# A change to a kernel

A Trainium2 kernel in raw Bass. Each change is traced through the code before it is run; then its result is given, and at the end why.

## The inputs

From the reference program:

~~~python
kernel_name = 'mk_xattn_ffn_d1_seqx_r4_3c2c3c'
~~~

The reference program's inputs, by name, type and shape:

~~~text
x: float32 [16, 256, 256]
ctx_1024: float32 [16, 256, 256]
L0_xattn_ifgate_w: float32 [16, 768]
L0_xattn_ifgate_b: float32 [16]
L0_xattn_outnorm_w: float32 [256]
L0_ffn_w1_w: float32 [1024, 256]
L0_ffn_w1_s: float32 [1024]
L0_ffn_w2_w: float32 [1024, 256]
L0_ffn_w2_s: float32 [1024]
L0_ffn_h1_w: float32 [1024, 1024]
L0_ffn_h1_s: float32 [1024]
L0_ffn_h2_w: float32 [1024, 1024]
L0_ffn_h2_s: float32 [1024]
L0_ffn_w3_w: float32 [256, 1024]
L0_ffn_w3_s: float32 [256]
~~~

## The kernel

This version passes the check below. Parts that the changes do not touch are left out, as marked.

~~~python
from contextlib import ExitStack
import numpy as np
import concourse.bass as bass
from concourse import mybir
ALU = mybir.AluOpType
ACT = mybir.ActivationFunctionType
AX = mybir.AxisListType
F32 = mybir.dt.float32
F32R = mybir.dt.float32r
BF16 = mybir.dt.bfloat16
I32 = mybir.dt.int32
P = 128
BATCH, SEQ, DIM = 16, 256, 256
HEADS, DH = 8, 32
HID = 1024
TILES = SEQ // P
CH = DIM // P
KH = HID // P
ROWGRP = P // DH
DV = DH + 1
CAP = 15.0
SCORE_SCALE = float(1.0 / np.sqrt(DH))
BACKEND_EPS, RMS_EPS, LN_EPS = 5e-05, 1e-06, 1e-05
MASKED = 1e30
RSQRT_SEED = 0x5F3759DF
W = 2
PAIRS = BATCH // W
NT = W * SEQ
Q = W * TILES
BH = W * HEADS
UNIT = 1024
# ... lines 32 to 36 left out
UNITS = UNIT_W3 + KH * DIM // UNIT
COLS = UNITS * UNIT
LOADS = ((0, 2), (0, 2), (1, 2), (1, 2), (1, 1), (1, 3), (2, 4), (2, 4), (3, 2))
LAYERS = 4
GELU = 4
STAGE = 4
RAW = 4
ROW_G, ROW_FLOOR, ROW_CHUNK = 0, 32, 64
ROWS = ROW_CHUNK + BH
GATE_COLS = ROW_FLOOR + BH
ROW_LOW = 64
SPLIT_COLS = ROW_LOW + GATE_COLS
SPLIT_WIDTH = SPLIT_COLS + HEADS
COMPARED_BEFORE_LAST = 6
RSQRT_STEPS = 11
NORM_STEPS = 3 + RSQRT_STEPS
MIX_STEPS = 8 + RSQRT_STEPS + 1
GATE_STEPS = 3
SCAN_STEPS = 6
RESIDUAL_STEPS = 3
MASK_STEPS = W * CH
EXP_STEPS = W * CH
SMAT_STEPS = W * ROWGRP
def build(nc, x, ctx_tok, ctx_t, gate_w, gate_b, outnorm_w, w_cols, scales, w3_s, out):
    with ExitStack() as stack:
        def sb(name, shape, dt=F32):
            return stack.enter_context(nc.sbuf_tensor(name, shape, dt))
        def sem(name):
            return stack.enter_context(nc.semaphore(name))
        x1_kept = nc.dram_tensor("x1_kept", [PAIRS, P, Q, DIM], F32, kind="Internal").ap()
        m_rows = nc.dram_tensor("m_rows", [BH, SEQ], F32, kind="Internal").ap()
# ... lines 68 to 79 left out
        xs = [sb(f"xs{n}", [P, Q, DIM]) for n in range(2)]
# ... lines 81 to 93 left out
        y_tmp = num[:, 0:Q * DIM].rearrange("p (b n) -> p b n", b=W)
        w3s_b = sb("w3s_b", [P, DIM])
# ... lines 96 to 112 left out
        ps_f = stack.enter_context(nc.psum_tensor("ps_f", [P, 4, NT], F32))
        ps_a = stack.enter_context(nc.psum_tensor("ps_a", [P, 4, NT], F32))
# ... lines 115 to 164 left out
        s_far = sem("s_far")
        s_near = sem("s_near")
        s_num = sem("s_num")
        s_mix = sem("s_mix")
        s_resid = sem("s_resid")
        s_x1kept = sem("s_x1kept")
        s_norm2 = sem("s_norm2")
        s_z2 = sem("s_z2")
        s_z2T = sem("s_z2T")
        s_z2hi = sem("s_z2hi")
        s_z2lo = sem("s_z2lo")
        s_ab = sem("s_ab")
        s_silu = sem("s_silu")
        s_hf = sem("s_hf")
        s_hi1 = sem("s_hi1")
        s_lo1 = sem("s_lo1")
        s_mm = sem("s_mm")
        s_gelu = sem("s_gelu")
        s_hi = sem("s_hi")
        s_lo = sem("s_lo")
        s_ymm = sem("s_ymm")
        s_ysc = sem("s_ysc")
        s_y = sem("s_y")
        s_out = sem("s_out")
        def first(j):
            return isinstance(j, int) and j == 0
        def early(j):
            return isinstance(j, int) and j == 1
        def zT(j):
            return work[:, 0:CH] if first(j) else zT_buf[:]
        def ctxT(j):
            return work[:, CH:2 * CH] if first(j) else ctxT_buf[:]
        def spare(j, n):
            return xs[1][:].rearrange("p q d -> p (q d)")[:, n * SEQ:(n + 1) * SEQ]
        def gate_low(j):
            return spare(j, 0)[0:GATE_COLS] if early(j) else decay[0:GATE_COLS, Q * DIM:Q * DIM + SEQ]
        def gate_sum(j):
            return spare(j, 1)[0:GATE_COLS] if early(j) else decay[0:GATE_COLS, Q * DIM + SEQ:Q * DIM + 2 * SEQ]
        def f_row(j):
            return spare(j, 2)[0:BH] if early(j) else state[0:BH, 0:SEQ]
        def m_row(j):
            return spare(j, 3)[0:BH] if early(j) else state[0:BH, SEQ:2 * SEQ]
        def gate_bank(j, n):
            return ps_f[:, n] if early(j) else ps_a[:, n]
        def resident(i):
            return xs[i % 2] if isinstance(i, int) else xs[0]
        def turn_of(i):
            return 2 * i % 4 if isinstance(i, int) else 0
        def reuse(eng, semaphore, value):
            if not (isinstance(value, int) and value <= 0):
                eng.wait_ge(semaphore, value)
        def score_tiles(b):
            return decay[:, b * HEADS * SEQ:(b + 1) * HEADS * SEQ].rearrange("p (c r n) -> p c r n", c=CH, r=ROWGRP)
        def decay_of(b, h, t):
            at = ((b * HEADS + h) * TILES + t) * P
            return decay[:, at:at + P]
        ORDER = [u for n in range(N_W1) for u in (UNIT_W1 + n, UNIT_W2 + n)] + list(range(UNIT_H1, UNITS))
        PER_SLOT = [len(range(n, UNITS, STAGE)) for n in range(STAGE)]
        def weights_in(eng, layer):
            eng.wait_ge(s_wgt[layer], 16 * sum(n == layer for n, _ in LOADS))
        def unit_landed(i, u):
            q = ORDER.index(u)
            return s_unit[q % STAGE], 16 * (PER_SLOT[q % STAGE] * i + q // STAGE + 1)
        def if_general(eng, path):
            eng.wait_ge(s_general, 1)
            with eng.If(eng.value_load(general[0:1, 0:1]) != 0):
                with eng.Fori(0, PAIRS) as i:
                    path(i)
        block = stack.enter_context(nc.Block())
        def raw(n):
            return decay[:, n % RAW * UNIT:(n % RAW + 1) * UNIT]
        def marks(n):
            return z[:].rearrange("p q d -> p (q d)")[:, n % 2 * UNIT // 2:(n % 2 + 1) * UNIT // 2].bitcast(BF16)
        @block.sync
        def _(sp):
            def load_z(j):
                reuse(sp, s_zT, j)
                sp.dma_start(z[:], x[j]).then_inc(s_zin, 16)
            def load_ctxT(j):
                reuse(sp, s_qk, W * j if j > 1 else 0)
                sp.dma_start(ctxT(j), ctx_t[j]).then_inc(s_ctxT[j % 2], 16)
            def load_v(j):
                reuse(sp, s_pv, Q * j)
                reuse(sp, s_kwt, j)
                sp.dma_start(v_aug[:], ctx_tok[j]).then_inc(s_v, 16)
            def load_x(j):
                if early(j):
                    sp.wait_ge(s_scan, SCAN_STEPS * 2)
                    sp.wait_ge(s_mst, 16 * 2)
                reuse(sp, s_out, 16 * (j - 1))
                sp.dma_start(xs[j % 2][:], x[j]).then_inc(s_xin[j % 2], 16)
            def keep_rows(j):
                sp.wait_ge(s_scan, SCAN_STEPS * j + 3)
                for b in range(W):
                    reuse(sp, s_mall[b], 16 * j)
                sp.dma_start(m_rows, m_row(j)).then_inc(s_mst, 16)
            def spread_max(j):
                sp.wait_ge(s_mst, 16 * j + 16)
                reuse(sp, s_pv, Q * j)
                if j:
                    sp.wait_ge(s_mix, MIX_STEPS * (j - 1) + 5)
                for b in range(W):
                    part = slice(b * HEADS, (b + 1) * HEADS)
                    sp.dma_start(decay[:, b * HEADS * SEQ:(b + 1) * HEADS * SEQ].rearrange("p (h t) -> p h t", h=HEADS),
                                 m_rows[part].rearrange("(o h) t -> o h t", o=1).to_broadcast([P, HEADS, SEQ]))\
                      .then_inc(s_mall[b], 16)
            def keep_x1(j):
                sp.wait_ge(s_resid, RESIDUAL_STEPS * (j + 1))
                sp.dma_start(x1_kept[j], xs[j % 2][:]).then_inc(s_x1kept, 16)
            def store(i):
                sp.wait_ge(s_y, W * (i + 1))
                sp.dma_start(out[i], xs[i % 2][:]).then_inc(s_out, 16)
            def load_raw(n):
                if n < RAW:
                    sp.wait_ge(s_mix, MIX_STEPS * PAIRS)
                else:
                    sp.wait_ge(s_inexact, n - RAW + 1)
                sp.dma_start(raw(n), w_cols[:, n * UNIT:(n + 1) * UNIT]).then_inc(s_raw[n % RAW], 16)
            load_z(0)
            sp.dma_start(gw_in, gate_w).then_inc(s_gw, 16)
            load_ctxT(0)
            sp.wait_ge(s_gb0, 1)
            sp.dma_start(gb_in[:], gate_b).then_inc(s_const, 16)
            load_z(1)
            load_ctxT(1)
            load_v(0)
            load_x(0)
            sp.dma_start(gain_b[:], outnorm_w.to_broadcast([P, DIM])).then_inc(s_gain, 16)
            sp.dma_start(scl[:], scales).then_inc(s_layer_const, 16)
            sp.dma_start(w3s_b[:], w3_s.to_broadcast([P, DIM])).then_inc(s_layer_const, 16)
            keep_rows(0)
            spread_max(0)
            keep_rows(1)
            spread_max(1)
            load_v(1)
            load_x(1)
            keep_x1(0)
            for i in range(PAIRS):
                j, g = i + 1, i + 2
                if j < PAIRS and j > 1:
                    load_x(j)
                if g < PAIRS:
                    load_z(g)
                    load_ctxT(g)
                    load_v(g)
                if j < PAIRS:
                    keep_x1(j)
                if g < PAIRS:
                    keep_rows(g)
                    spread_max(g)
                if i == PAIRS - 2:
                    for n in range(COMPARED_BEFORE_LAST + RAW):
                        load_raw(n)
                if i == PAIRS - 1:
                    for n in range(COMPARED_BEFORE_LAST + RAW, UNITS):
                        load_raw(n)
                store(i)
            sp.wait_ge(s_x1kept, 16 * PAIRS)
            sp.wait_ge(s_out, 16 * PAIRS)
            def general_path(i):
                g = PAIRS + i
                sp.wait_ge(s_out, 16 * g)
                sp.sem_inc(s_alone, 1)
                sp.dma_start(xs[0][:], x1_kept[bass.ds(i, 1)].rearrange("b p q d -> (b p) q d")).then_inc(s_x1in, 16)
                for q, u in enumerate(ORDER):
                    if q < STAGE:
                        sp.wait_ge(s_ymm, Q * g)
                    elif q < 2 * STAGE:
                        sp.wait_ge(s_ab, KH * g + (KH // 2 if q < STAGE + 2 else KH))
                    else:
                        sp.wait_ge(s_mm, 2 * KH * g + q - 2 * STAGE + 1)
                    sp.sem_inc(s_alone, 1)
                    sp.dma_start(stage[:, q % STAGE * UNIT:(q % STAGE + 1) * UNIT], w_cols[:, u * UNIT:(u + 1) * UNIT])\
                      .then_inc(s_unit[q % STAGE], 16)
                sp.wait_ge(s_y, W * g + W)
                sp.sem_inc(s_alone, 1)
                sp.dma_start(out[bass.ds(i, 1)].rearrange("b p q d -> (b p) q d"), xs[0][:]).then_inc(s_out, 16)
                sp.wait_ge(s_out, 16 * g + 16)
                sp.sem_inc(s_alone, 1)
            if_general(sp, general_path)
        @block.gpsimd
        def _(pool):
            pool.memset(gb_in[:], 0.0).then_inc(s_gb0, 1)
            def load_weights(loads):
                for n in loads:
                    layer, units = LOADS[n]
                    start = sum(u for _, u in LOADS[:n]) * UNIT
                    part = slice(start, start + units * UNIT)
                    pool.dma_start(wgt[:, part], w_cols[:, part]).then_inc(s_wgt[layer], 16)
            def weigh_keys(j):
                pool.wait_ge(s_ecols, j + 1)
                pool.wait_ge(s_v, 16 * j + 16)
                reuse(pool, s_z2T, j)
                for b in range(W):
                    w = e_cols[:, 0, 1, b * HEADS:(b + 1) * HEADS].rearrange("p (h o) -> p h o", o=1).to_broadcast([P, HEADS, DH])
                    last = pool.tensor_tensor(k_wt[:, b], v_aug[:, b * TILES, :, 0:DH], w, ALU.mult)
                last.then_inc(s_kwt, 1)
            def split_keys_low(j):
                pool.wait_ge(s_keys_hi, j + 1)
                pool.tensor_tensor(keys_lo, ctxT(j), keys_hi.bitcast(F32), ALU.subtract).then_inc(s_keys_lo, 1)
            def split_normed_low(j):
                pool.wait_ge(s_zhi, j + 1)
                pool.tensor_tensor(normed_lo, zT(j), normed_hi.bitcast(F32), ALU.subtract).then_inc(s_zlo, 1)
# ... lines 368 to 397 left out
            def general_path(i):
                pool.sem_inc(s_alone, 1)
            if_general(pool, general_path)
        @block.scalar
        def _(act):
            def split_keys(j):
                act.wait_ge(s_ctxT[j % 2], 16 * (j // 2) + 16)
                reuse(act, s_gate, j)
                if j >= 2:
                    act.wait_ge(s_mm, 2 * KH * (j - 2) + KH)
                act.activation(keys_hi, ctxT(j), ACT.Copy).then_inc(s_keys_hi, 1)
            def take_zT(j):
                act.wait_ge(s_zT, j + 1)
                source = ps_f[:, 0:CH] if early(j) else ps_a[:, 0:CH]
                act.activation(zT(j), source, ACT.Copy).then_inc(s_zTe, 1)
                reuse(act, s_gate, j)
                if j >= 2:
                    act.wait_ge(s_mm, 2 * KH * (j - 2) + KH)
                act.activation(normed_hi, source, ACT.Copy).then_inc(s_zhi, 1)
            def take_gate_low(j):
                act.wait_ge(s_gate, j + 1)
                act.activation(gate_low(j), gate_bank(j, 2)[ROW_LOW:SPLIT_COLS, 0:SEQ], ACT.Copy).then_inc(s_gate_low, 1)
            def soft_cap(j):
                act.wait_ge(s_gate_sum, j + 1)
                act.activation(rows[0:GATE_COLS], gate_sum(j), ACT.Tanh, bias=gb[:], scale=1.0 / CAP).then_inc(s_gact, 1)
            def softplus(j):
                act.preload_act_table_set("natural_log_exp_and_others")
                act.wait_ge(s_gact, GATE_STEPS * j + 1)
                if j >= 2:
                    act.wait_ge(s_num, j)
                act.activation(f_row(j), rows[ROW_FLOOR:GATE_COLS], ACT.Exp, scale=-CAP).then_inc(s_gact, 1)
                act.wait_ge(s_gact, GATE_STEPS * j + 2)
                act.activation(f_row(j), f_row(j), ACT.Ln, bias=1.0).then_inc(s_gact, 1)
            def take_cols(j):
                act.wait_ge(s_colT, j + 1)
                reuse(act, s_mask, MASK_STEPS * j)
                act.activation(cols[:].rearrange("p t r -> p (t r)"), gate_bank(j, 2)[:, SEQ:SEQ + TILES * ROWS], ACT.Copy)\
                   .then_inc(s_cols, 1)
            def decay_cols(j):
                act.wait_ge(s_cols, j + 1)
                reuse(act, s_num, j)
                for k, r0 in enumerate((ROW_FLOOR, ROW_CHUNK)):
                    last = act.activation(e_cols[:, :, k, :], cols[:, :, r0:r0 + BH], ACT.Exp)
                last.then_inc(s_ecols, 1)
            def decays(j):
                for n in range(EXP_STEPS):
                    act.wait_ge(s_mask, MASK_STEPS * j + n + 1)
                    part = decay[:, n * ROWGRP * SEQ:(n + 1) * ROWGRP * SEQ]
                    act.activation(part, part, ACT.Exp, scale=-1.0).then_inc(s_exp, 1)
            def take_near(j):
                act.wait_ge(s_pv, Q * j + W)
                dst = num[:].rearrange("p (b t e) -> p b t e", b=W, t=TILES)[:, :, 0]
                act.activation(dst, ps_a[:, 2:4, 0:HEADS * DV], ACT.Copy).then_inc(s_near, 1)
            def take_z2T(j):
                act.wait_ge(s_z2T, j + 1)
                act.activation(z2_hi, ps_a[:, 0:CH], ACT.Copy).then_inc(s_z2hi, 1)
            def silu(i, m):
                bank = (turn_of(i) + 2 * m) % 4
                act.wait_ge(s_ab, KH * i + m + 1)
                act.activation(work[:, m % 2], ps_f[:, bank], ACT.Silu, scale=scl[:, 0, m:m + 1]).then_inc(s_silu, 1)
            def hi_1(i, m):
                act.wait_ge(s_hf, KH * i + m + 1)
                act.activation(h_hi[0][:, m], work[:, 2 + m % 2], ACT.Copy).then_inc(s_hi1, 1)
            def gelu(i, layer, m):
# ... lines 462 to 465 left out
                else:
                    act.wait_ge(s_lo, n - GELU + 1)
                act.activation(work[:, m % GELU], ps_f[:, (turn_of(i) + m) % 4], ACT.Gelu,
                               scale=scl[:, 2 + layer, m:m + 1]).then_inc(s_gelu, 1)
# ... lines 470 to 522 left out
            def general_path(i):
                take_z2T(PAIRS + i)
                batch(PAIRS + i, False, False)
            if_general(act, general_path)
        @block.vector
        def _(dve):
            count = {}
            def link(chain, base, ins):
                count[chain] = count.get(chain, 0) + 1
                ins.then_inc(chain, 1)
                dve.wait_ge(chain, base + count[chain])
            def rsqrt(chain, base, tile, n):
                v, half, prod, y = (tile[:, k, 0:n] for k in range(4))
                link(chain, base, dve.tensor_scalar(half.bitcast(I32), v.bitcast(I32), 1, None, ALU.logical_shift_right))
                link(chain, base, dve.tensor_scalar(y.bitcast(I32), half.bitcast(I32), -1.0, float(RSQRT_SEED), ALU.mult, ALU.add))
                for _ in range(3):
                    link(chain, base, dve.tensor_tensor(prod, y, y, ALU.mult))
                    link(chain, base, dve.scalar_tensor_tensor(prod, prod, -0.5, v, ALU.mult, ALU.mult))
                    link(chain, base, dve.scalar_tensor_tensor(y, prod, 1.5, y, ALU.add, ALU.mult))
            def norm_stats(chain, j, src):
                base = NORM_STEPS * j
                count[chain] = 0
                for q in range(Q):
                    last = dve.bn_stats(stats[:, q], src[:, q])
                link(chain, base, last)
                if not isinstance(j, int):
                    dve.sem_inc(s_alone, 1)
                for q in range(Q):
                    last = dve.bn_aggr(mv[:, q], stats[:, q])
                link(chain, base, last)
                link(chain, base, dve.tensor_scalar(nw[:, 0, 0:Q], mv[:, :, 1], LN_EPS, None, ALU.add))
            def norm_rsqrt(chain, j):
                rsqrt(chain, NORM_STEPS * j, nw, Q)
                assert count[chain] == NORM_STEPS
            def norm_apply(j, src, dst, done):
                for q in range(Q):
                    last = dve.tensor_scalar(dst[:, q], src[:, q], mv[:, q, 0:1], nw[:, 3, q:q + 1], ALU.subtract, ALU.mult)
                last.then_inc(done, 1)
                dve.wait_ge(done, j + 1)
            def norm_1_stats(j):
                dve.wait_ge(s_zin, 16 * j + 16)
                norm_stats(s_norm1, j, z)
            def norm_1_apply(j):
                norm_apply(j, z, z, s_z)
            def norm_2_stats(j, src):
                norm_stats(s_norm2, j, src)
            def norm_2_apply(j, src):
                norm_apply(j, src, z2, s_z2)
            def split_gate_weights():
                dve.memset(gw_split[:].bitcast(F32), 0.0).then_inc(s_cleared, 1)
                dve.wait_ge(s_gw, 16)
                dve.tensor_copy(gw[:, 0:CH], gw_in[:, 0:CH])
                dve.tensor_tensor(gw[:, CH:2 * CH], gw_in[:, CH:2 * CH], gw_in[:, 2 * CH:3 * CH], ALU.add).then_inc(s_gw_split, 1)
                dve.wait_ge(s_gw_split, 1)
                dve.wait_ge(s_cleared, 2)
                for k, r0 in enumerate((ROW_G, ROW_FLOOR)):
                    at = slice(HEADS + r0, 2 * HEADS + r0)
                    dve.tensor_copy(gw_split[:, :, at], gw[:, :, k * HEADS:(k + 1) * HEADS]).then_inc(s_gw_split, 1)
                dve.wait_ge(s_gw_split, 3)
                for k, r0 in enumerate((ROW_G, ROW_FLOOR)):
# ... lines 583 to 586 left out
            def add_gate_low(j):
                dve.wait_ge(s_gate_low, j + 1)
                dve.tensor_tensor(gate_sum(j), gate_bank(j, 2)[0:GATE_COLS, 0:SEQ], gate_low(j), ALU.add).then_inc(s_gate_sum, 1)
            def scan_f(j):
                dve.wait_ge(s_gact, GATE_STEPS * j + GATE_STEPS)
                n = SCAN_STEPS * j
                f = f_row(j)
                dve.tensor_tensor_scan(f, f, f, 0.0, ALU.add, ALU.max).then_inc(s_scan, 1)
                dve.wait_ge(s_scan, n + 1)
                g = rows[ROW_G:ROW_G + BH]
                dve.scalar_tensor_tensor(g, g, CAP, f, ALU.mult, ALU.add).then_inc(s_scan, 1)
                dve.wait_ge(s_scan, n + 2)
            def scan_m(j):
                n = SCAN_STEPS * j
                f, m = f_row(j), m_row(j)
                g = rows[ROW_G:ROW_G + BH]
                reuse(dve, s_mst, 16 * j)
                dve.tensor_tensor_scan(m, g, g, -MASKED, ALU.max, ALU.max).then_inc(s_scan, 1)
                dve.wait_ge(s_scan, n + 3)
                c = m[:, P - 1:P]
                dve.tensor_tensor(rows[ROW_FLOOR:GATE_COLS], f, m, ALU.subtract).then_inc(s_scan, 1)
                dve.tensor_scalar(rows[ROW_CHUNK:ROWS, 0:P], g[:, 0:P], c, None, ALU.subtract).then_inc(s_scan, 1)
                dve.tensor_scalar(rows[ROW_CHUNK:ROWS, P:SEQ], m[:, P:SEQ], -1.0, c, ALU.mult, ALU.add).then_inc(s_scan, 1)
            def masks(j):
                dve.wait_ge(s_cols, j + 1)
                for b in range(W):
                    dve.wait_ge(s_mall[b], 16 * j + 16)
                    for c in range(CH):
                        for h in range(c * ROWGRP, (c + 1) * ROWGRP):
                            for t in range(TILES):
                                part = decay_of(b, h, t)
                                row = ROW_G + b * HEADS + h
                                last = dve.scalar_tensor_tensor(part, part, cols[:, t, row:row + 1], future[:],
                                                                ALU.subtract, ALU.add)
                        last.then_inc(s_mask, 1)
            def floors(j):
                dve.wait_ge(s_ecols, j + 1)
                e = e_cols[:, :, 0, :].rearrange("p t (b h) -> p b t h", b=W)
                for b in range(W):
                    last = dve.tensor_scalar(floor[:, b], e[:, b], BACKEND_EPS, None, ALU.add)
                last.then_inc(s_floor, 1)
            def weigh_scores(j, b):
                for r in range(ROWGRP):
                    dve.wait_ge(s_qk, W * j + b + 1)
                    dve.wait_ge(s_exp, EXP_STEPS * j + CH * (b + 1))
                    s = score_tiles(b)[:, :, r]
                    dve.scalar_tensor_tensor(s, ps_a[:, r].rearrange("p (c n) -> p c n", c=CH), SCORE_SCALE, s, ALU.mult, ALU.mult)\
                       .then_inc(s_smat, 1)
            def take_state(j):
                dve.wait_ge(s_st, j + 1)
                mask = head_mask[:].rearrange("p c h d -> p (c h d)").rearrange("p (o n) -> p o n", o=1)\
                    .to_broadcast([P, W, HEADS * DV])
                dve.tensor_tensor(state[:].rearrange("p (b n) -> p b n", b=W), ps_a[:, 0:W, 0:HEADS * DV], mask, ALU.mult)\
                   .then_inc(s_state, 1)
            def take_far(j):
                dve.wait_ge(s_farmm, j + 1)
                far = state[:].rearrange("p (b h d) -> p b h d", b=W, d=DV)
                u = e_cols[:, 1, 1, :].rearrange("p (b h o) -> p b h o", b=W, o=1).to_broadcast([P, W, HEADS, DV])
                dve.tensor_tensor(far, ps_a[:, 0:W, 0:HEADS * DV].rearrange("p b (h d) -> p b h d", d=DV), u, ALU.mult)\
                   .then_inc(s_far, 1)
            def take_num(j):
                dve.wait_ge(s_far, j + 1)
                dve.wait_ge(s_pv, Q * j + Q)
                dst = num[:].rearrange("p (b t e) -> p b t e", b=W, t=TILES)[:, :, 1]
                dve.tensor_tensor(dst, ps_a[:, 2:4, 0:HEADS * DV], state[:].rearrange("p (b n) -> p b n", b=W), ALU.add)\
                   .then_inc(s_num, 1)
            def mix_divide(j):
                count[s_mix] = 0
                base = MIX_STEPS * j
                total = heads[:, :, DH]
                dve.wait_ge(s_near, j + 1)
                dve.wait_ge(s_num, j + 1)
                dve.wait_ge(s_floor, j + 1)
                link(s_mix, base, dve.scalar_tensor_tensor(den[:, 0], total, -1.0, total, ALU.mult, ALU.max))
                link(s_mix, base, dve.scalar_tensor_tensor(den[:, 0], den[:, 0], BACKEND_EPS,
                                                           floor[:].rearrange("p b t h -> p (b t h)"), ALU.add, ALU.max))
                link(s_mix, base, dve.reciprocal(den[:, 1], den[:, 0]))
            def mix_square(j):
                base = MIX_STEPS * j
                sq = h_sq.rearrange("p (n d) -> p n d", d=DH)
                link(s_mix, base, dve.tensor_tensor(sq, heads[:, :, 0:DH], heads[:, :, 0:DH], ALU.mult))
                link(s_mix, base, dve.tensor_reduce(rms[:, 2], sq, AX.X, ALU.add))
                link(s_mix, base, dve.tensor_tensor(rms[:, 2], rms[:, 2], den[:, 1], ALU.mult))
                link(s_mix, base, dve.scalar_tensor_tensor(rms[:, 2], rms[:, 2], 1.0 / DH, den[:, 1], ALU.mult, ALU.mult))
                link(s_mix, base, dve.tensor_scalar(rms[:, 0], rms[:, 2], RMS_EPS, None, ALU.add))
            def mix_rsqrt(j):
                base = MIX_STEPS * j
                rsqrt(s_mix, base, rms, Q * HEADS)
                link(s_mix, base, dve.tensor_tensor(den[:, 0], rms[:, 3], den[:, 1], ALU.mult))
                assert count[s_mix] == MIX_STEPS
            def residual(j):
                n = RESIDUAL_STEPS * j
                h = heads[:, :, 0:DH]
                per_head = den[:, 0].rearrange("p (h o) -> p h o", o=1).to_broadcast([P, Q * HEADS, DH])
                dve.tensor_tensor(h, h, per_head, ALU.mult).then_inc(s_resid, 1)
                dve.wait_ge(s_resid, n + 1)
                if j == 0:
                    dve.wait_ge(s_gain, 17)
                split = h.rearrange("p (q h) d -> p q h d", q=Q)
                gain = gain_b[:].rearrange("p (o h d) -> p o h d", o=1, d=DH).to_broadcast([P, Q, HEADS, DH])
                dve.tensor_tensor(split, split, gain, ALU.mult).then_inc(s_resid, 1)
                dve.wait_ge(s_resid, n + 2)
                dve.wait_ge(s_xin[j % 2], 16 * (j // 2) + 16)
                kept = xs[j % 2][:].rearrange("p q (h d) -> p (q h) d", d=DH)
                dve.tensor_tensor(kept, h, kept, ALU.add).then_inc(s_resid, 1)
                dve.wait_ge(s_resid, n + 3)
            def take_z2T(j):
                dve.wait_ge(s_z2hi, j + 1)
                dve.tensor_tensor(z2_lo, ps_a[:, 0:CH], z2_hi.bitcast(F32), ALU.subtract).then_inc(s_z2lo, 1)
            def swiglu(i, m):
                n = KH * i + m
                bank = (turn_of(i) + 2 * m + 1) % 4
                dve.wait_ge(s_silu, n + 1)
                if m >= 2:
                    dve.wait_ge(s_lo1, n - 1)
                dve.scalar_tensor_tensor(work[:, 2 + m % 2], ps_f[:, bank], scl[:, 1, m:m + 1], work[:, m % 2],
                                         ALU.mult, ALU.mult).then_inc(s_hf, 1)
            def lo_1(i, m):
                dve.wait_ge(s_hi1, KH * i + m + 1)
                dve.tensor_tensor(h_lo[0][:, m], work[:, 2 + m % 2], h_hi[0][:, m].bitcast(F32), ALU.subtract).then_inc(s_lo1, 1)
            def lo(i, layer, m):
                dve.wait_ge(s_hi, 2 * KH * i + KH * layer + m + 1)
                dve.tensor_tensor(h_lo[1 - layer][:, m], work[:, m % GELU], h_hi[1 - layer][:, m].bitcast(F32),
                                  ALU.subtract).then_inc(s_lo, 1)
            def finish(i):
                kept = resident(i)[:].rearrange("p (b t) d -> p b (t d)", b=W)
                scale = w3s_b[:].rearrange("p (o d) -> p o d", o=1).to_broadcast([P, TILES, DIM])
                for b in range(W):
                    dve.wait_ge(s_ymm, Q * i + W * TILES - W + b + 1)
                    bank = (turn_of(i) + b) % 4
                    dve.tensor_tensor(y_tmp[:, b].rearrange("p (t d) -> p t d", t=TILES),
                                      ps_f[:, bank].rearrange("p (t d) -> p t d", t=TILES), scale, ALU.mult).then_inc(s_ysc, 1)
                if isinstance(i, int):
                    dve.wait_ge(s_x1kept, 16 * i + 16)
                for b in range(W):
                    dve.wait_ge(s_ysc, W * i + b + 1)
                    dve.tensor_tensor(kept[:, b], y_tmp[:, b], kept[:, b], ALU.add).then_inc(s_y, 1)
            def compare(n):
                if n == 0:
                    for layer in range(LAYERS):
                        weights_in(dve, layer)
                dve.wait_ge(s_raw[n % RAW], 16 * (n // RAW) + 16)
                if n >= 2:
                    dve.wait_ge(s_inexact, n - 1)
                dve.scalar_tensor_tensor(marks(n), raw(n), 1.0, wgt[:, n * UNIT:(n + 1) * UNIT].bitcast(F32),
                                         ALU.mult, ALU.not_equal, accum_out=inexact[:, n:n + 1]).then_inc(s_inexact, 1)
            def sum_inexact():
                dve.wait_ge(s_inexact, UNITS)
                dve.tensor_reduce(inexact_sum[:], inexact[:], AX.X, ALU.add).then_inc(s_inexact_sum, 1)
            def decide():
                dve.wait_ge(s_inexact_all, 1)
                dve.tensor_scalar(general[:], ps_a[0:1, 0, 0:1], 0.0, None, ALU.is_gt).then_inc(s_general, 1)
            def batch(i, a_stage, g_stage, last=False):
                j, g = i + 1, i + 2
                for m in range(KH):
                    swiglu(i, m)
                    if m >= 1:
                        lo_1(i, m - 1)
                lo_1(i, KH - 1)
                if a_stage:
                    masks(j)
                    floors(j)
# ... lines 749 to 767 left out
                if a_stage:
                    mix_square(j)
                    mix_rsqrt(j)
                    residual(j)
                    norm_2_stats(j, xs[j % 2])
                for m in range(KH):
                    lo(i, 1, m)
                    if a_stage and m == 1:
                        norm_rsqrt(s_norm2, j)
                        norm_2_apply(j, xs[j % 2])
                    if g_stage and m == 2:
                        add_gate_low(g)
                    if g_stage and m == 3:
                        scan_f(g)
                    if g_stage and m == 4:
                        scan_m(g)
                    if last:
                        compare(COMPARED_BEFORE_LAST + KH + m)
                    elif a_stage and not g_stage and m >= KH - COMPARED_BEFORE_LAST:
                        compare(m - KH + COMPARED_BEFORE_LAST)
                if last:
                    sum_inexact()
                if a_stage:
                    take_z2T(j)
                finish(i)
                if last:
                    decide()
            dve.memset(rows[:], 0.0).then_inc(s_cleared, 1)
            norm_1_stats(0)
            norm_rsqrt(s_norm1, 0)
            norm_1_apply(0)
            split_gate_weights()
            dve.wait_ge(s_const, 16)
            dve.tensor_scalar(gb[:], gb_in[:], 1.0 / CAP, None, ALU.mult).then_inc(s_gb, 1)
            add_gate_low(0)
            scan_f(0)
            scan_m(0)
            norm_1_stats(1)
            norm_rsqrt(s_norm1, 1)
            norm_1_apply(1)
            dve.wait_ge(s_gain, 16)
            dve.tensor_scalar(gain_b[:], gain_b[:], 1.0, None, ALU.add).then_inc(s_gain, 1)
            dve.wait_ge(s_ident, 8)
            masks(0)
            floors(0)
            weigh_scores(0, 0)
            add_gate_low(1)
            weigh_scores(0, 1)
            take_state(0)
            scan_f(1)
            scan_m(1)
            take_far(0)
# ... lines 820 to 823 left out
            residual(0)
            norm_2_stats(0, xs[0])
            norm_rsqrt(s_norm2, 0)
            norm_2_apply(0, xs[0])
            take_z2T(0)
            dve.wait_ge(s_layer_const, 32)
            for i in range(PAIRS):
                batch(i, i + 1 < PAIRS, i + 2 < PAIRS, last=i == PAIRS - 1)
            def general_path(i):
                g = PAIRS + i
                dve.wait_ge(s_x1in, 16 * i + 16)
                norm_2_stats(g, xs[0])
                norm_rsqrt(s_norm2, g)
                norm_2_apply(g, xs[0])
                take_z2T(g)
                batch(g, False, False)
            if_general(dve, general_path)
        @block.tensor
        def _(pe):
            def turn(src, to, done):
                for c in range(CH):
                    for q in range(Q):
                        last = pe.transpose(to[:, c, q * P:(q + 1) * P], src[:, q, c * P:(c + 1) * P], ident[:])
                last.then_inc(done, 1)
            def turn_z(j):
                pe.wait_ge(s_z, j + 1)
                if j >= 2:
                    pe.wait_ge(s_num, j)
                turn(z, ps_f[:, 0:CH] if early(j) else ps_a[:, 0:CH], s_zT)
            def turn_z2(j):
                pe.wait_ge(s_z2, j + 1)
                if isinstance(j, int) and j + 1 < PAIRS:
                    pe.wait_ge(s_zhi, j + 2)
                turn(z2, ps_a[:, 0:CH], s_z2T)
            def gates(j):
# ... lines 859 to 861 left out
                if j >= 2:
                    pe.wait_ge(s_num, j)
                to = gate_bank(j, 2)[0:SPLIT_COLS, 0:SEQ]
                for b in range(W):
                    at = slice(HEADS * (1 - b), HEADS * (1 - b) + SPLIT_COLS)
                    for c in range(CH):
                        for part in (keys_hi, keys_lo):
                            pe.matmul(to, gw_split[:, CH + c, at], part[:, c, b * SEQ:(b + 1) * SEQ],
                                      start=(b == 0 and c == 0 and part is keys_hi), stop=False)
                pe.wait_ge(s_zlo, j + 1)
                for b in range(W):
                    at = slice(HEADS * (1 - b), HEADS * (1 - b) + SPLIT_COLS)
                    for c in range(CH):
                        for part in (normed_hi, normed_lo):
                            last = pe.matmul(to, gw_split[:, c, at], part[:, c, b * SEQ:(b + 1) * SEQ], start=False,
                                             stop=(b == W - 1 and c == CH - 1 and part is normed_lo))
                last.then_inc(s_gate, 1)
            def turn_rows(j):
                pe.wait_ge(s_scan, SCAN_STEPS * j + SCAN_STEPS)
                for t in range(TILES):
                    at = SEQ + t * ROWS
                    last = pe.transpose(gate_bank(j, 2)[:, at:at + ROWS], rows[:, t * P:(t + 1) * P], ident[0:ROWS, 0:ROWS])
                last.then_inc(s_colT, 1)
            def scores(j, b):
# ... lines 886 to 890 left out
                else:
                    pe.wait_ge(s_smat, SMAT_STEPS * j + ROWGRP)
                for t in range(TILES):
                    for c in range(CH):
                        for r in range(ROWGRP):
                            d = slice(r * DH, (r + 1) * DH)
                            col = (c * TILES + t) * P
                            at = slice((b * TILES + t) * P, (b * TILES + t + 1) * P)
                            last = pe.matmul(ps_a[:, r, col:col + P], ctxT(j)[d, c, at], zT(j)[d, c, at], start=True, stop=True)
                last.then_inc(s_qk, 1)
            def make_state(j):
                pe.wait_ge(s_kwt, j + 1)
                pe.wait_ge(s_smat, SMAT_STEPS * j + SMAT_STEPS)
                for b in range(W):
                    for c in range(CH):
                        h = slice(c * ROWGRP, (c + 1) * ROWGRP)
                        last = pe.matmul(ps_a[:, b, c * ROWGRP * DV:(c + 1) * ROWGRP * DV], k_wt[:, b, h, :],
                                         v_aug[:, b * TILES, h, :], start=True, stop=True)
                last.then_inc(s_st, 1)
            def values(j, t, b):
                if t == 1:
                    pe.wait_ge(s_near, j + 1)
                for h in range(HEADS):
                    last = pe.matmul(ps_a[:, 2 + b, h * DV:(h + 1) * DV], decay_of(b, h, t), v_aug[:, b * TILES + t, h, :],
                                     start=True, stop=True)
                last.then_inc(s_pv, 1)
            def read_state(j):
                pe.wait_ge(s_state, j + 1)
                for b in range(W):
                    at = slice((b * TILES + 1) * P, (b * TILES + 2) * P)
                    for c in range(CH):
                        n = ROWGRP * DV
                        last = pe.matmul(ps_a[:, b, c * n:(c + 1) * n], zT(j)[:, c, at],
                                         state[:, (b * CH + c) * n:(b * CH + c + 1) * n], start=True, stop=True)
                last.then_inc(s_farmm, 1)
            def columns(u, col, width, as_is):
                if as_is:
                    slot = ORDER.index(u) % STAGE
                    return stage[:, slot * UNIT + col:slot * UNIT + col + width]
                return wgt[:, u * UNIT + col:u * UNIT + col + width]
            def moving(a, as_is):
                return a.bitcast(F32) if as_is else a
            def swiglu(i, m, as_is):
                bank = (turn_of(i) + 2 * m) % 4
                if m == 1:
                    reuse(pe, s_ysc, W * i)
                if m >= 2:
                    pe.wait_ge(s_hf, KH * i + m - 1)
                per = KH // N_W1
                for half, base in enumerate((UNIT_W1, UNIT_W2)):
                    if as_is and m % per == 0:
                        pe.wait_ge(*unit_landed(i - PAIRS, base + m // per))
                    for c in range(CH):
                        w = columns(base + m // per, (m % per * CH + c) * P, P, as_is)
                        pe.matmul(ps_f[:, bank + half], w, moving(z2_hi[:, c], as_is), start=(c == 0), stop=False)
                        last = pe.matmul(ps_f[:, bank + half], w, moving(z2_lo[:, c], as_is), start=False, stop=(c == CH - 1))
                last.then_inc(s_ab, 1)
            def hidden(i, layer, m, ks, as_is):
                group = KH * layer + m
                unit = UNIT_H1 + group
                bank = (turn_of(i) + m) % 4
                if ks[0] == 0:
                    if as_is:
                        pe.wait_ge(*unit_landed(i - PAIRS, unit))
                    if group < 4:
                        pe.wait_ge(s_hf, KH * i + 7 + group // 2)
                    else:
                        pe.wait_ge(s_gelu, 2 * KH * i + group - 3)
                for k in ks:
                    if m < 2:
                        if layer == 0:
                            pe.wait_ge(s_lo1, KH * i + k + 1)
                        else:
                            pe.wait_ge(s_lo, 2 * KH * i + k + 1)
                    w = columns(unit, k * P, P, as_is)
                    pe.matmul(ps_f[:, bank], w, moving(h_hi[layer][:, k], as_is), start=(k == 0), stop=False)
                    last = pe.matmul(ps_f[:, bank], w, moving(h_lo[layer][:, k], as_is), start=False, stop=(k == KH - 1))
                if ks[-1] == KH - 1:
                    last.then_inc(s_mm, 1)
            def hidden_layer(i, layer, as_is, between, within, after):
                for k in range(KH - 1):
                    for m in range(2):
                        hidden(i, layer, m, (k,), as_is)
                    between(k)
                for m in range(2):
                    hidden(i, layer, m, range(KH - 1, KH), as_is)
                    after(m)
                for m in range(2, KH):
                    hidden(i, layer, m, range(KH // 2), as_is)
                    within(m)
                    hidden(i, layer, m, range(KH // 2, KH), as_is)
                    after(m)
            def project(i, as_is):
                per = UNIT // DIM
                def part(b, t, ks):
                    bank = (turn_of(i) + b) % 4
                    q = b * TILES + t
                    for k in ks:
                        if as_is and k % per == 0:
                            pe.wait_ge(*unit_landed(i - PAIRS, UNIT_W3 + k // per))
                        pe.wait_ge(s_lo, 2 * KH * i + KH + max(k + 1, 5 + b))
                        w = columns(UNIT_W3 + k // per, k % per * DIM, DIM, as_is)
                        to = ps_f[:, bank, t * DIM:(t + 1) * DIM]
                        pe.matmul(to, moving(h_hi[0][:, k, q * P:(q + 1) * P], as_is), w, start=(k == 0), stop=False)
                        last = pe.matmul(to, moving(h_lo[0][:, k, q * P:(q + 1) * P], as_is), w, start=False, stop=(k == KH - 1))
                    return last
                for b in range(W):
                    part(b, 0, range(KH - 1))
                for b in range(W):
                    part(b, 0, range(KH - 1, KH)).then_inc(s_ymm, 1)
                for b in range(W):
                    part(b, 1, range(KH)).then_inc(s_ymm, 1)
            def count_inexact():
                pe.wait_ge(s_inexact_sum, 1)
                pe.matmul(ps_a[0:1, 0, 0:1], inexact_sum[:], ones[:], start=True, stop=True).then_inc(s_inexact_all, 1)
            def batch(i, a_stage, g_stage, as_is=False, last=False):
                j, g = i + 1, i + 2
                if as_is:
                    pe.wait_ge(s_y, W * i)
                weights_in(pe, 0)
                pe.wait_ge(s_z2lo, i + 1)
                for m in range(KH):
                    swiglu(i, m, as_is)
                    if a_stage and m == 4:
                        scores(j, 0)
                def after_2(m):
                    if a_stage and m == 3:
                        scores(j, 1)
                    if a_stage and m == 5:
                        make_state(j)
                        values(j, 0, 0)
                    if a_stage and m == 6:
                        read_state(j)
                def after_3(m):
                    if g_stage and m == 2:
                        gates(g)
                    if a_stage and m == 6:
                        turn_z2(j)
                    if g_stage and m == 7:
                        turn_rows(g)
                def within_2(m):
                    if a_stage and m == 6:
                        values(j, 0, 1)
                    if a_stage and m == 7:
                        values(j, 1, 0)
                def between_2(k):
                    pass
                def between_3(k):
                    if a_stage and k == 0:
                        values(j, 1, 1)
                    if g_stage and k == 3:
                        turn_z(g)
                def within_3(m):
                    pass
                weights_in(pe, 1)
                hidden_layer(i, 0, as_is, between_2, within_2, after_2)
                weights_in(pe, 2)
                hidden_layer(i, 1, as_is, between_3, within_3, after_3)
                weights_in(pe, 3)
                project(i, as_is)
                if last:
                    count_inexact()
            def keep_clock(products):
                for _ in range(products):
                    pe.matmul(ps_f[:, 3, 0:P], ident[:], ident[:], start=True, stop=True)
            pe.wait_ge(s_ident, 5)
            keep_clock(12)
            turn_z(0)
            gates(0)
            keep_clock(12)
            pe.wait_ge(s_cleared, 1)
            turn_rows(0)
            turn_z(1)
            scores(0, 0)
            gates(1)
            scores(0, 1)
            make_state(0)
            for b in range(W):
                values(0, 0, b)
            read_state(0)
            for b in range(W):
                values(0, 1, b)
            turn_rows(1)
            keep_clock(24)
# ... lines 1075 to 1078 left out
            def general_path(i):
                turn_z2(PAIRS + i)
                batch(PAIRS + i, False, False, as_is=True)
            if_general(pe, general_path)
def kernel(x, ctx_1024, L0_xattn_ifgate_w, L0_xattn_ifgate_b, L0_xattn_outnorm_w, L0_ffn_w1_w, L0_ffn_w1_s, L0_ffn_w2_w,
# ... lines 1084 to 1086 left out
    def tok(a):
        return np.ascontiguousarray(np.asarray(a).reshape(PAIRS, Q, P, DIM).transpose(0, 2, 1, 3))
    ctx = np.asarray(ctx_1024)
    v_aug = np.ones((PAIRS, P, Q, HEADS, DV), np.float32)
    v_aug[..., 0:DH] = tok(ctx).reshape(PAIRS, P, Q, HEADS, DH)
    ctx_t = np.ascontiguousarray(ctx.reshape(PAIRS, NT, CH, P).transpose(0, 3, 2, 1))
    def up(w):
        return np.asarray(w).reshape(N_W1, KH // N_W1, P, CH, P).transpose(0, 4, 1, 3, 2).reshape(N_W1, P, UNIT)
    def square(w):
        return np.asarray(w).reshape(KH, P, KH, P).transpose(0, 3, 2, 1).reshape(KH, P, UNIT)
    def down(w):
        n = KH * DIM // UNIT
        return np.asarray(w).reshape(DIM, n, KH // n, P).transpose(1, 3, 2, 0).reshape(n, P, UNIT)
    w_units = np.concatenate([up(L0_ffn_w1_w), up(L0_ffn_w2_w), square(L0_ffn_h1_w), square(L0_ffn_h2_w),
                              down(L0_ffn_w3_w)])
# ... lines 1102 to 1109 left out
    arrays = {
        "x": tok(x), "ctx_tok": v_aug, "ctx_t": ctx_t, "gate_w": gate_w, "gate_b": gate_b,
        "outnorm_w": np.ascontiguousarray(np.asarray(L0_xattn_outnorm_w).reshape(1, DIM)),
        "w_cols": w_cols, "scales": scales, "w3_s": np.ascontiguousarray(np.asarray(L0_ffn_w3_s).reshape(1, DIM)),
    }
    nc = bacc.Bacc("TRN2", target_bir_lowering=False, num_devices=1, dynamic_dma_scratch_size=8192)
    args = {n: nc.dram_tensor(n, a.shape, F32, kind="ExternalInput").ap() for n, a in arrays.items()}
    out = nc.dram_tensor("out", (PAIRS, P, Q, DIM), F32, kind="ExternalOutput").ap()
    build(nc, out=out, **args)
    got = run_bass_kernel_spmd(nc, [arrays], core_ids=[0]).results[0]["out"]
    return np.ascontiguousarray(np.asarray(got).transpose(0, 2, 1, 3).reshape(BATCH, SEQ, DIM))
~~~

## The check

Each version is built for the chip and then run in the instruction-level simulator with its race detector on. The run must end, and the outputs must be finite and agree with the reference within bounds. A version can fail by a data race, a semaphore race, a deadlock, NaN or inf, wrong values, a read of memory that it has not written, or a refusal by the build. The simulator fills memory that was never written with NaN and refuses most reads of bytes that still belong to an earlier tile.

## Change 1, to the kernel above

~~~diff
--- before.py
+++ after.py
@@ -186,6 +186,9 @@
         s_ysc = sem("s_ysc")
         s_y = sem("s_y")
         s_out = sem("s_out")
+        s_tail_scaled = sem("s_tail_scaled")
+        s_tail_y = sem("s_tail_y")
+        s_tail_out = [sem(f"s_tail_out{n}") for n in range(Q - 1)]
         def first(j):
             return isinstance(j, int) and j == 0
         def early(j):
@@ -274,6 +277,14 @@
             def store(i):
                 sp.wait_ge(s_y, W * (i + 1))
                 sp.dma_start(out[i], xs[i % 2][:]).then_inc(s_out, 16)
+            def store_last(i):
+                for q in range(Q):
+                    b, t = q // TILES, q % TILES
+                    if t:
+                        sp.wait_ge(s_y, W * i + b + 1)
+                    else:
+                        sp.wait_ge(s_tail_y, b + 1)
+                    sp.dma_start(out[i][:, q], xs[i % 2][:, q]).then_inc(s_out if q == Q - 1 else s_tail_out[q], 16)
             def load_raw(n):
                 if n < RAW:
                     sp.wait_ge(s_mix, MIX_STEPS * PAIRS)
@@ -318,7 +329,11 @@
                 if i == PAIRS - 1:
                     for n in range(COMPARED_BEFORE_LAST + RAW, UNITS):
                         load_raw(n)
-                store(i)
+                    store_last(i)
+                else:
+                    store(i)
+            for n in range(Q - 1):
+                sp.wait_ge(s_tail_out[n], 16)
             sp.wait_ge(s_x1kept, 16 * PAIRS)
             sp.wait_ge(s_out, 16 * PAIRS)
             def general_path(i):
@@ -721,6 +736,21 @@
                 for b in range(W):
                     dve.wait_ge(s_ysc, W * i + b + 1)
                     dve.tensor_tensor(kept[:, b], y_tmp[:, b], kept[:, b], ALU.add).then_inc(s_y, 1)
+            def finish_last(i):
+                for q in range(Q):
+                    b, t = q // TILES, q % TILES
+                    at, bank = slice(t * DIM, (t + 1) * DIM), (turn_of(i) + b) % 4
+                    dve.wait_ge(s_ymm, Q * i + q + 1)
+                    scaled = dve.tensor_tensor(y_tmp[:, b, at], ps_f[:, bank, at], w3s_b[:], ALU.mult)
+                    if t:
+                        scaled.then_inc(s_ysc, 1)
+                        dve.wait_ge(s_ysc, W * i + b + 1)
+                    else:
+                        scaled.then_inc(s_tail_scaled, 1)
+                        dve.wait_ge(s_tail_scaled, b + 1)
+                        dve.wait_ge(s_x1kept, 16 * i + 16)
+                    kept = resident(i)[:, q]
+                    dve.tensor_tensor(kept, y_tmp[:, b, at], kept, ALU.add).then_inc(s_y if t else s_tail_y, 1)
             def compare(n):
                 if n == 0:
                     for layer in range(LAYERS):
@@ -789,9 +819,11 @@
                     sum_inexact()
                 if a_stage:
                     take_z2T(j)
-                finish(i)
                 if last:
+                    finish_last(i)
                     decide()
+                else:
+                    finish(i)
             dve.memset(rows[:], 0.0).then_inc(s_cleared, 1)
             norm_1_stats(0)
             norm_rsqrt(s_norm1, 0)
@@ -980,7 +1012,7 @@
                     within(m)
                     hidden(i, layer, m, range(KH // 2, KH), as_is)
                     after(m)
-            def project(i, as_is):
+            def project(i, as_is, last):
                 per = UNIT // DIM
                 def part(b, t, ks):
                     bank = (turn_of(i) + b) % 4
@@ -994,6 +1026,11 @@
                         pe.matmul(to, moving(h_hi[0][:, k, q * P:(q + 1) * P], as_is), w, start=(k == 0), stop=False)
                         last = pe.matmul(to, moving(h_lo[0][:, k, q * P:(q + 1) * P], as_is), w, start=False, stop=(k == KH - 1))
                     return last
+                if last:
+                    for b in range(W):
+                        for t in range(TILES):
+                            part(b, t, range(KH)).then_inc(s_ymm, 1)
+                    return
                 for b in range(W):
                     part(b, 0, range(KH - 1))
                 for b in range(W):
@@ -1047,7 +1084,7 @@
                 weights_in(pe, 2)
                 hidden_layer(i, 1, as_is, between_3, within_3, after_3)
                 weights_in(pe, 3)
-                project(i, as_is)
+                project(i, as_is, last)
                 if last:
                     count_inexact()
             def keep_clock(products):
~~~

### Trace

1. Hunks in diff order.
 - Semaphores: `s_tail_scaled`, `s_tail_y` and three `s_tail_out` are new.
 - SP `store_last`: four stores of `xs[i % 2][:, q]`, on `s_tail_out[0..2]` and `s_out`.
 - SP loop end: `store_last(i)` at i = 7, `store(i)` otherwise, then waits on the three tail semaphores.
 - DVE `finish_last`: per q, a scale out of `ps_f` into `y_tmp`, then an add into `resident(i)[:, q]`.
 - DVE `batch`: `finish_last` replaces `finish` when `last`.
 - PE `project`: a `last` parameter; b outer, t inner, each `part` over all k.
 - PE `batch`: passes `last`.

2. Constants: W = 2, TILES = 2, Q = 4, PAIRS = 8, KH = 8, DIM = 256. The last pair is i = 7, so `turn_of(7)` = 14 % 4 = 2. Bank for b = 0 is 2 and for b = 1 is 3. One bank of `ps_f` is 512 fp32 columns, 2 KiB; t = 0 uses columns 0..255 and t = 1 uses 256..511 of the same bank.

3. Output stores. Does each store follow its own add? q = 0 waits `s_tail_y` >= 1, q = 1 waits `s_y` >= 15, q = 2 `s_tail_y` >= 2, q = 3 `s_y` >= 16. DVE produces exactly these: `s_y` stands at 14 after i = 6, t = 1 adds raise it to 15 and 16, t = 0 adds raise `s_tail_y` to 1 and 2. Each store reads only its own q slice and a later add writes another slice. This is closed by those four waits.

4. Store completion counts. `s_out` receives 16 per pair for i = 0..6, which is 112, and 16 more from q = 3, which is 128 = 16 * PAIRS. The other three increments each sit on a private semaphore, so no two in-flight DMAs fill one count. The general path's `sp.wait_ge(s_out, 16 * g)` with g = 8 still asks 128, and the tail waits come before it. There is no semaphore race here.

5. DVE chain in `finish_last`. For q = 0 the scale increments `s_tail_scaled` to 1 and the next line waits for 1 before the add reads `y_tmp`. For q = 1, `s_ysc` goes 14 to 15 and the wait is 15. For q = 2, `s_tail_scaled` 2; q = 3, `s_ysc` 16. The general path's `reuse(pe, s_ysc, W * i)` at i = 8 asks 16, which is reached. `s_x1kept` >= 128 is waited at q = 0, before any write of `xs[1]`; the t = 1 adds come later in the same queue. `w3s_b` was covered by `dve.wait_ge(s_layer_const, 32)` before the batches. Shapes are all [128, 256], with only one PSUM input, so the operands are legal.

6. PE counts and progress. `s_ymm` is 28 after seven pairs. The new order raises it at (0,0) 29, (0,1) 30, (1,0) 31, (1,1) 32, which matches `Q * i + q + 1` for q = 0..3. PE needs only `s_lo`, up to 16 * 7 + 8 + 8 = 128, and every `lo(7, 1, m)` precedes `finish_last` on DVE. `count_inexact` follows `project`, and `sum_inexact` precedes `finish_last`, so there is no cycle. The general path calls `project` with `last` False and keeps the old order.

7. Accumulation flags. In the new order group (0,0) is finished, with `stop` at k = 7, before group (0,1) starts with `start=(k == 0)` in bank 2. The Trainium skill's PSUM page says a starting matmul clears bits for the whole bank but leaves data alone, so the finished columns keep their values. Sums are correct on this point.

8. Bank sharing between PE and DVE. Question: what separates DVE's q = 0 read from PE's (0,1) writes? DVE runs
 `dve.wait_ge(s_ymm, Q * i + q + 1)`, which is `s_ymm` >= 29, then reads `ps_f[:, 2, 0:256]`.
 PE, having raised 29 at the end of `part(0, 0)`, continues with `part(0, 1)` into `ps_f[:, 2, 256:512]`. Its waits are `s_lo` >= 120 + max(k + 1, 5), at most 128, already met by k = 7 of `part(0, 0)`. No wait on `s_tail_scaled`, `s_ysc` or `s_tail_y` stands between the parts. Sixteen matmuls of 256 columns, all 128 partitions, therefore run into bank 2 with nothing ordering them against the DVE read.

9. Does disjointness of columns save it? The PSUM page states that a TensorE write and a VectorE access to the same bank and quadrant collide even at disjoint columns, without arbitration, and that guarding must go by bank. All four quadrants are used by both sides, so no partition separation exists.

10. How did the old order fare? It issued (0,0), (1,0), (0,1), (1,1), raising 29..32, and `finish` waited `Q * i + W * TILES - W + b + 1`: 31 for b = 0, when both halves of bank 2 were complete and PE was in bank 3; 32 for b = 1, when all was complete. Both the wait and the order kept every read clear of PE's bank. The change drops both at once.

11. Second instance. At q = 2 DVE waits 31 and reads `ps_f[:, 3, 0:256]`, while PE runs `part(1, 1)` into bank 3, columns 256..511. No line orders those either. For q = 1 (`s_ymm` >= 30, bank 2) PE is in bank 3, and for q = 3 PE is past `ps_f`; those two are clean.

12. Can timing hide it? DVE may still be in `compare(21)` or `sum_inexact` when 29 is reached, so an overlap in time depends on durations. After `lo` m = 7, PE still has the k = 7 end of `part(0, 0)`, then 16 matmuls for `part(0, 1)`. DVE has one 1024-element compare and a small reduction. The spans are of similar size, so overlap is plausible; in any case no semaphore provides an order, and an order-based detector sees the pair on every schedule. Left-out lines of `batch` lie before the printed tail, so they cannot add a wait inside `project`.

13. Weighing. Stores, counts, chains, flags and operands hold. The fault is the unordered same-bank access: PE writes bank 2 during DVE's q = 0 read, repeated in bank 3 for q = 2. No value error or hang is met before it. The forecast is a data race in the form of a PSUM bank conflict; what could spare it is only a check by actual time with DVE late.

Verdict before the run: it fails with a data race (chance of passing: 12 in 100).

### Result

The version failed with a data race.

~~~text
PsumBankConflict: PSUM bank conflict (core 0): DVE READ(ps_f) and the earlier PE WRITE(ps_f) both use PSUM bank 2, partitions 0-31, and nothing orders them: the earlier instruction is PE instruction #3944 and engine DVE is only synchronized with PE instructions through #3928.
Prior Instruction I-9404 :  PE Matmult out=[dt.float32@ps_f_set+1280:[[2048, 128], [1, 256]]] in=[dt.float32r@wgt_set+22272:[[22528, 128], [1, 256]], dt.float32r@h_lo0_set+3712:[[4096, 128], [1, 128]]] start_tensor_calc=False stop_tensor_calc=True tile_size=(128, 128) tile_position=(0, 0)  update:S[s_ymm]++1
Current Instruction I-4330 : DVE TensorTensor wait:S[s_ymm]>=29 out=[dt.float32@num_set:[[1056, 128], [1, 256]]] in=[dt.float32@ps_f_set+1024:[[2048, 128], [1, 256]], dt.float32@w3s_b_set:[[256, 128], [1, 256]]] op=AluOpType.mult  update:S[s_tail_scaled]++1
~~~

## Trying a fix

Steps 8 and 9 found it: PE #3944, writing `ps_f_set+1280`, ends `part(0, 1)`; DVE's `s_ymm` >= 29 covers only #3928, sixteen matmuls earlier, and reads bank 2 at +1024. Step 11's bank 3 pair needs mending too: four banks, one per q, keep the early halves.

~~~diff
--- before.py
+++ after.py
@@ -740,5 +740,5 @@
                 for q in range(Q):
                     b, t = q // TILES, q % TILES
-                    at, bank = slice(t * DIM, (t + 1) * DIM), (turn_of(i) + b) % 4
+                    at, bank = slice(t * DIM, (t + 1) * DIM), (turn_of(i) + q) % 4
                     dve.wait_ge(s_ymm, Q * i + q + 1)
                     scaled = dve.tensor_tensor(y_tmp[:, b, at], ps_f[:, bank, at], w3s_b[:], ALU.mult)
@@ -1015,7 +1015,8 @@
             def project(i, as_is, last):
                 per = UNIT // DIM
+                per_bank = 1 if last else TILES
                 def part(b, t, ks):
-                    bank = (turn_of(i) + b) % 4
                     q = b * TILES + t
+                    bank = (turn_of(i) + q // per_bank) % 4
                     for k in ks:
                         if as_is and k % per == 0:
~~~

The four parts now use banks 2, 3, 0, 1, so each DVE read meets a bank PE has finished. New risk: banks 0 and 1 still held GELU inputs for m = 6 and 7. The `s_lo` >= 128 wait at k = 7 of `part(0, 0)` comes first and likely covers those reads through left-out lines. The general path reuses banks only after `s_y` >= 16. No count changes, so a pass is expected. Chance of passing: 92 in 100.

The patched version passed the check.

The run confirms that the reported conflict is gone and no fault shows behind it; the patched version was not run on a chip. The two hunks, tested only together, cure the fault: the four parts of the last pair use four banks, no wait is added, and the early half stores stay. The forecast's cover for the reads of banks 0 and 1 rested on left-out lines. No other printed place needs mending.

## Why change 1 failed

The deciding rule is the Trainium skill's PSUM page: guard by bank and quadrant, not by address. It says that two engines that access one bank and quadrant at the same time raise `PSUM_COLLISION`, and that the reader mostly gets wrong data, so a chip run can be harmed; change 1 was not run on a chip. Before the change, `finish` read a bank only after both of its halves were complete.

The trace in hindsight. Step 8 decided the case by naming the pair that was reported, and step 9 supplied the rule for disjoint columns. The doubt in step 12, whether timing could hide the pair, is settled for the check, which asks for an order; its estimate of durations remains untested. Step 11's second pair was not reached by the message; in the patched version that read goes to bank 0 while PE writes bank 1.

Step 4 gives a ground for "no two in-flight DMAs fill one count" only for the other three stores, not for `store(6)` and the q = 3 store, which share `s_out`. Its conclusion stands, because after `store(6)` the next wait on `s_out` asks for the full 128.

To carry over. When a change drains PSUM results in smaller pieces, or reorders the matmuls that fill them, check every bank and quadrant that TensorE may write after each increment that releases a reader, up to its next wait on that reader; disjoint columns of one bank and quadrant do not separate the two.
